# A change to a kernel

A Trainium2 kernel in raw Bass. Each change is traced through the code before it is run; then its result is given, and at the end why.

## The inputs

The reference program's inputs, by name, type and shape:

~~~text
x: float32 [6250, 256]
src: int32 [206250]
dst: int32 [206250]
edge_weight: float32 [206250]
L0_gnn_epsilon: float32 [1, 1]
L0_gnn_w1: float32 [512, 256]
L0_gnn_b1: float32 [512]
L0_gnn_g1: float32 [512]
L0_gnn_beta1: float32 [512]
L0_gnn_w2: float32 [256, 512]
L0_gnn_b2: float32 [256]
L0_gnn_g2: float32 [256]
L0_gnn_beta2: float32 [256]
L0_ffn_Wr: float32 [256, 8]
L0_ffn_br: float32 [8]
L0_ffn_ln_g: float32 [8, 256]
L0_ffn_ln_b: float32 [8, 256]
L0_ffn_W1: float32 [8, 256, 1024]
L0_ffn_b1: float32 [8, 1024]
L0_ffn_W2: float32 [8, 1024, 256]
L0_ffn_b2: float32 [8, 256]
~~~

## The kernel

This version passes the check below. Parts that the changes do not touch are left out, as marked.

~~~python
from contextlib import ExitStack
import concourse.bass as bass
from concourse import mybir
P = 128
F32 = mybir.dt.float32
I32 = mybir.dt.int32
ALU = mybir.AluOpType
ACT = mybir.ActivationFunctionType
AX_X = mybir.AxisListType.X
DVE = mybir.EngineType.DVE
LN_EPS = 1e-5
RING = 16
HALF = RING // 2
SELS = 4
GROUP = 7
ROUTED = 2
class Chain:
    def __init__(self, eng, sem):
        self.eng, self.sem, self.n, self.loop = eng, sem, 0, None
    def value(self):
        if self.loop is None:
            return self.n
        i, start, per = self.loop
        return i * per + self.n
    def __call__(self, ins):
        self.n += 1
        ins.then_inc(self.sem, 1)
        self.eng.wait_ge(self.sem, self.value())
    def enter(self, i, per):
        self.loop = (i, self.n, per)
    def leave(self, passes):
        _, start, per = self.loop
        assert self.n - start == per, (self.n - start, per)
        self.n, self.loop = start + per * passes, None
def gnn_moe(nc, x, src_rows, dst_rows, weight_rows, src_cols, dst_cols, weight_cols, epsilon,
            w1t, w2t, gnn_rows, g1t, beta1t, wr, br, ln_gt, ln_bt, expert_w1, expert_w2,
            expert_bias, consts, out):
    NODES, D = x.shape
    NT = NODES // P
    NG = NT // GROUP
# ... lines 41 to 53 stand in the diff
    slot_out = nc.dram_tensor("slot_outputs", (SLOT_TILES * P, D), F32, kind="Internal").ap()
    with ExitStack() as ctx:
        def sb(name, shape, dt=F32):
            return ctx.enter_context(nc.sbuf_tensor(name, shape, dt))
        def sem(name):
            return ctx.enter_context(nc.semaphore(name))
        region_a = sb("region_a", [P, E * DC * FF])
        region_b = sb("region_b", [P, E * FC * D])
        agg = sb("agg", [P, NT * D])
        const = sb("const", [P, 4 * P + 1])
        ident, before, iota, ones = (const[:, n * P:(n + 1) * P] for n in range(4))
        bank = [ctx.enter_context(nc.psum_tensor(f"bank{n}", [P, BOUND], F32)) for n in range(8)]
        xn = region_a[:, 0:NT * D]
        used = [0]
        def carve(n, dt=F32):
            at = used[0]
            used[0] += n
            assert used[0] <= E * FC * D
            view = region_b[:, at:at + n]
            return view if dt is F32 else view.bitcast(dt)
        w1_sb = sb("w1_sb", [P, DC * HID])
        w2_sb = sb("w2_sb", [P, HC * D])
        rows_sb = sb("rows_sb", [P, HID + 3 * D])
        b1_row, b2_row, g2_row, beta2_row = (rows_sb[:, a:b] for a, b in (
            (0, HID), (HID, HID + D), (HID + D, HID + 2 * D), (HID + 2 * D, HID + 3 * D)))
        small = sb("small", [P, 2 * HC + DC * E + E + 2 * E * DC + 1])
        at = 0
        views = []
        for width in (HC, HC, DC * E, E, E * DC, E * DC, 1):
            views.append(small[:, at:at + width])
            at += width
        g1_col, beta1_col, wr_sb, br_row, ln_g_col, ln_b_col, eps_col = views
        logits = sb("logits", [P, NT * E])
        share = sb("share", [P, ROUTED * NT])
# ... lines 88 to 96 stand in the diff
        staged = carve(RING, I32)
        border = carve(5 * P)
        border_rows = carve(3 * P)
        border_at = carve(1, I32)
# ... lines 101 to 120 stand in the diff
            at = used_agg[0]
            used_agg[0] += n
            assert used_agg[0] <= NT * D
            view = agg[:, at:at + n]
            return view if dt is F32 else view.bitcast(dt)
        x_in = carve_agg(2 * D).rearrange("p (r d) -> p r d", r=2)
        xt = carve_agg(2 * D).rearrange("p (r d) -> p r d", r=2)
        bias = carve_agg(2 * (FF + D)).rearrange("p (r d) -> p r d", r=2)
# ... lines 129 to 144 left out
        s_dstf = sem("dst_float_ready")
# ... lines 146 to 151 left out
        s_staged = sem("indices_staged")
        s_gather = [sem(f"gathered{n}") for n in range(RING)]
        s_select = sem("selection_ready")
        s_partial = sem("partial_sum_ready")
        s_added = sem("partial_sum_added")
        s_claimed = sem("slots_claimed")
# ... lines 158 to 166 stand in the diff
        s_z1, s_z1t, s_a1, s_m2, s_h2 = (sem(n) for n in ("z1_ready", "z1_turned", "act1_ready", "product2_ready", "product2_taken"))
        s_y, s_yt, s_yc, s_lg, s_lt = (sem(n) for n in ("y_ready", "y_turned", "y_copied", "logits_ready", "logits_taken"))
        s_shift, s_exp, s_both, s_count, s_routed = (sem(n) for n in ("shifted_ready", "exponentials_ready", "choice_ready", "counts_ready", "routing_ready"))
        s_row = sem("row_tile_staged")
        s_sent = [sem(f"rows_sent{k}") for k in range(GROUP)]
        s_wait = sem("pool_waited")
        s_settle = sem("dve_settled")
# ... lines 174 to 176 left out
        s_xt, s_xs, s_f1, s_hb, s_ht, s_ge, s_f2, s_ys = (sem(n) for n in (
# ... lines 178 to 184 left out
        s_sum = sem("sum_ready")
        s_out = sem("out_stored")
        block = ctx.enter_context(nc.Block())
        def group_rows(dram, g):
# ... lines 189 to 200 stand in the diff
            for g in range(NG):
                sp.wait_ge(s_xn, g + 1)
                sp.dma_start(group_rows(x_scratch, g), tiled(xn[:, g * GROUP * D:(g + 1) * GROUP * D])).then_inc(s_xn_stored, 16)
            params = ((w1_sb[:, :].rearrange("p (c n) -> p c n", c=DC), w1t.rearrange("(c p) n -> p c n", p=P)),
                      (w2_sb[:, :].rearrange("p (c n) -> p c n", c=HC), w2t.rearrange("(c p) n -> p c n", p=P)),
                      (rows_sb[:, :], gnn_rows.to_broadcast([P, HID + 3 * D])), (g1_col, g1t), (beta1_col, beta1t),
                      (wr_sb.rearrange("p (c n) -> p c n", c=DC), wr.rearrange("(c p) n -> p c n", p=P)),
                      (br_row, br.to_broadcast([P, E])), (ln_g_col, ln_gt), (ln_b_col, ln_bt),
                      (eps_col, epsilon.to_broadcast([P, 1])))
            for dst, src in params:
                sp.dma_start(dst, src).then_inc(s_param, 16)
# ... lines 212 to 234 stand in the diff
            def load_rows(j, r):
                sp.dma_start(x_in[:, r, :], slot_in[bass.ds(j * P, P), :]).then_inc(s_xin[r], 16)
# ... lines 237 to 260 stand in the diff
            with sp.Fori(0, NG - 1) as g:
                sp.wait_ge(s_sum, (g + 1) * GROUP)
                sp.dma_start(group_rows(out, g), tiled(x1_group)).then_inc(s_out, 16)
                sp.wait_ge(s_out, (g + 1) * 16)
                load_x1(g + 1)
            sp.wait_ge(s_sum, NT)
            sp.dma_start(group_rows(out, NG - 1), tiled(x1_group)).then_inc(s_out, 16)
            sp.wait_ge(s_out, 16 * NG)
        @block.scalar
        def _(act):
            for g in range(NG):
# ... lines 272 to 309 stand in the diff
                for half in range(2):
                    act.wait_ge(s_ht, j * 2 + half + 1)
                    nc.scalar.activation(hid_t[:, half * BOUND:(half + 1) * BOUND], bank[half][:, :], ACT.Gelu).then_inc(s_ge, 1)
            with act.Fori(0, PAIRS) as i:
# ... lines 314 to 317 left out
            def stage(g, first):
                if not first:
                    act.wait_ge(s_sum, g * GROUP)
                nc.scalar.copy(slot_stage.rearrange("p (c k) -> p c k", c=ROUTED),
                               place[:, :].rearrange("p (c t) -> p c t", c=ROUTED)[:, :, bass.ds(g * GROUP, GROUP)]).then_inc(s_idx, 1)
# ... lines 323 to 326 left out
        def _(pool):
            nc.gpsimd.memset(zeros[:, :], 0.0).then_inc(s_zero, 1)
            pool.wait_ge(s_border_at, 1)
            for n, rows in enumerate((src_rows, dst_rows, weight_rows)):
                dst = border_rows[:, n * P:(n + 1) * P]
                pool.indirect_dma_start(dst[0:NT - 1, :] if n == 2 else dst[0:NT - 1, :].bitcast(I32), None, rows,
                                        bass.IndirectOffsetOnAxis(ap=border_at[0:NT - 1, :], axis=0)).then_inc(s_border_rows, 16)
            pool.wait_ge(s_xn_stored, 16 * NG)
# ... lines 335 to 344 left out
            with pool.Fori(0, NG) as g:
                for k in range(GROUP):
                    pool.wait_ge(s_row, g * GROUP + k + 1)
                    pool.sem_inc(s_wait, 1)
                    for c in range(ROUTED):
                        at = place_stage[:, c * GROUP + k:c * GROUP + k + 1]
                        pool.indirect_dma_start(slot_in, bass.IndirectOffsetOnAxis(ap=at, axis=0), row_stage[:, k, :], None).then_inc(s_sent[k], 16)
            for r in range(2):
                pool.wait_ge(s_y_stored[r], 16 * ((SLOT_TILES + 1 - r) // 2))
            def fetch(g, first):
                pool.wait_ge(s_idx, g + 1)
                for k in range(GROUP):
                    if not first:
                        pool.wait_ge(s_sum, g * GROUP + k + 1 - GROUP)
                    pool.sem_inc(s_wait, 1)
                    for c, dst in enumerate((first_y, second_y)):
                        at = slot_stage[:, c * GROUP + k:c * GROUP + k + 1]
                        pool.indirect_dma_start(dst[:, k, :], None, slot_out, bass.IndirectOffsetOnAxis(ap=at, axis=0)).then_inc(s_pair[k], 16)
# ... lines 363 to 366 left out
        def _(pe):
            pe.sem_inc(s_partial, RING)
            pe.wait_ge(s_const, 16)
            pe.wait_ge(s_dstf, 1)
            CH = ET // 4
            for n in range(4):
                nc.tensor.matmul(bank[n][:, 0:CH], ones[0:1, :], dstf[0:1, n * CH:(n + 1) * CH], start=True, stop=True).then_inc(s_bcast, 1)
# ... lines 374 to 431 stand in the diff
            pe.wait_ge(s_weights, 32 * E)
            def turn_rows(j, r, m):
                pe.wait_ge(s_xin[r], m * 16 + 16)
                for c in range(DC):
                    ins = nc.tensor.transpose(bank[4][:, c * P:(c + 1) * P], x_in[:, r, c * P:(c + 1) * P], ident)
                ins.then_inc(s_xt, 1)
            def up(j, r, e):
                pe.wait_ge(s_xs, j + 1)
                for half in range(2):
                    for c in range(DC):
                        w = w1_all[:, bass.ds(e * (DC * FF) + (c * FF + half * BOUND), BOUND)]
                        ins = nc.tensor.matmul(bank[2 + half][:, :], xt[:, r, c * P:(c + 1) * P], w, start=(c == 0), stop=(c == DC - 1))
                    ins.then_inc(s_f1, 1)
            def turn_hidden(j):
                for half in range(2):
                    pe.wait_ge(s_hb, j * 2 + half + 1)
                    for c in range(4):
                        at = half * BOUND + c * P
                        ins = nc.tensor.transpose(bank[half][:, c * P:(c + 1) * P], hid[:, at:at + P], ident)
                    ins.then_inc(s_ht, 1)
            def down(j, e):
                for c in range(FC):
# ... lines 454 to 456 left out
                    ins = nc.tensor.matmul(bank[5][:, 0:D], hid_t[:, c * P:(c + 1) * P], w, start=(c == 0), stop=(c == FC - 1))
                ins.then_inc(s_f2, 1)
# ... lines 459 to 461 left out
            turn_rows(1, 1, 0)
            def slot_tile(j, r, m, e, e_next):
                turn_hidden(j)
                if e_next is not None:
# ... lines 466 to 473 stand in the diff
                for r in range(2):
                    slot_tile(i * 2 + r, r, i, e[r], e[r + 1])
            for j in range(2 * PAIRS, SLOT_TILES):
                e = [pe.value_load(tile_expert[0:1, n:n + 1], min_val=0, max_val=E - 1) for n in range(j, min(j + 2, SLOT_TILES))] + [None]
                slot_tile(j, j % 2, j // 2 if j + 2 < SLOT_TILES else None, e[0], e[1])
        @block.vector
        def _(dve):
# ... lines 481 to 497 stand in the diff
            border_of = const[0:NT - 1, 4 * P:4 * P + 1]
            chain(dve.tensor_scalar(junk, lo_f[0:NT - 1, :], border_of, None, ALU.is_lt))
            chain(dve.tensor_reduce(cnt, junk, AX_X, ALU.add))
            dve.tensor_scalar(dead, cnt, 0.5, 65536.0, ALU.is_lt, ALU.mult)
            dve.tensor_scalar(border_at[0:NT - 1, :], cnt, -1.0, 0.0, ALU.add, ALU.max).then_inc(s_border_at, 1)
            dve.wait_ge(s_border_rows, 48)
            chain(dve.tensor_scalar(base, border_of, -128.0, None, ALU.mult))
            dve.tensor_copy(border[0:NT - 1, 0:P], border_rows[0:NT - 1, 0:P].bitcast(I32))
            dve.tensor_copy(border[0:NT - 1, 2 * P:3 * P], border_rows[0:NT - 1, 2 * P:3 * P])
            chain(dve.tensor_scalar(base, base, dead, None, ALU.add))
            dve.tensor_scalar(border[0:NT - 1, P:2 * P], border_rows[0:NT - 1, P:2 * P].bitcast(I32), base, None, ALU.add).then_inc(s_border_in, 1)
# ... lines 509 to 518 stand in the diff
                for k in range(GROUP):
                    t = g * GROUP + k
                    ins = dve.bn_stats(stats[:, k * 6:k * 6 + 6], xn[:, t * D:(t + 1) * D])
                chain(ins)
                for k in range(GROUP):
                    ins = dve.bn_aggr(moments[:, 2 * k:2 * k + 2], stats[:, k * 6:k * 6 + 6])
                chain(ins)
                dve.tensor_scalar(moments[:, 1::2], moments[:, 1::2], LN_EPS, None, ALU.add).then_inc(s_sqrt_in, 1)
                dve.wait_ge(s_sqrt, g + 1)
                chain(dve.reciprocal(rstd[:, :], rstd[:, :]))
                for k in range(GROUP):
                    t = g * GROUP + k
                    ins = dve.tensor_scalar(xn[:, t * D:(t + 1) * D], xn[:, t * D:(t + 1) * D], moments[:, 2 * k:2 * k + 1],
                                            rstd[:, k:k + 1], ALU.subtract, ALU.mult)
                ins.then_inc(s_xn, 1)
            dve.sem_inc(s_plan, 1)
            def build_select(n, k):
                dve.tensor_scalar(select[:, k % SELS, :], iota, rel_sb[:, bass.ds(n, 1)], wgt_sb[:, bass.ds(n, 1)],
# ... lines 537 to 623 stand in the diff
            def over_experts(per_tok):
                return per_tok.rearrange("p (t e) -> p t e", e=1).to_broadcast([P, NT, E])
            def over_tokens(per_e):
                return per_e.rearrange("p (t e) -> p t e", t=1).to_broadcast([P, NT, E])
            top, total, key_top, denom = per_token
            chain(dve.tensor_reduce(top, te(logits[:, :]), AX_X, ALU.max))
            dve.tensor_tensor(te(work), te(logits[:, :]), over_experts(top), ALU.subtract).then_inc(s_shift, 1)
# ... lines 631 to 645 left out
            dve.tensor_tensor(both, onehot0, onehot1, ALU.add).then_inc(s_both, 1)
# ... lines 647 to 687 left out
            def stage_rows(g, first):
                for k in range(GROUP):
# ... lines 690 to 693 left out
                    dve.tensor_copy(row_stage[:, k, :], agg[:, bass.ds((g * GROUP + k) * D, D)]).then_inc(s_row, 1)
# ... lines 695 to 698 left out
            def scale_rows(j, r, e):
                dve.wait_ge(s_xt, j + 1)
                for c in range(DC):
                    at = bass.ds(e * DC + c, 1)
                    ins = dve.tensor_scalar(xt[:, r, c * P:(c + 1) * P], bank[4][:, c * P:(c + 1) * P], ln_g_col[:, at], ln_b_col[:, at], ALU.mult, ALU.add)
                ins.then_inc(s_xs, 1)
            def add_bias(j, r, m):
                dve.wait_ge(s_bias[r], m * 16 + 16)
                for half in range(2):
                    cols = slice(half * BOUND, (half + 1) * BOUND)
                    dve.wait_ge(s_f1, j * 2 + half + 1)
                    dve.tensor_tensor(hid[:, cols], bank[2 + half][:, :], bias[:, r, cols], ALU.add).then_inc(s_hb, 1)
            def take_output(j, r):
                dve.wait_ge(s_y_free, j + 1)
# ... lines 713 to 718 stand in the diff
            scale_rows(1, 1, e1)
            def slot_tile(j, r, m, m_next, e_after):
                if m_next is not None:
                    add_bias(j + 1, 1 - r, m_next)
                if e_after is not None:
                    scale_rows(j + 2, r, e_after)
                take_output(j, r)
            with dve.Fori(0, PAIRS) as i:
                _, e = nc.values_load_multi_w_load_instructions(tile_expert[0:1, bass.ds(i * 2, 4)], engines=[DVE], min_val=0, max_val=E - 1)
# ... lines 728 to 732 left out
            with dve.Fori(0, NG) as g:
                dve.wait_ge(s_x1g, g * 16 + 16)
                for k in range(GROUP):
                    dve.wait_ge(s_pair[k], g * (16 * ROUTED) + 16 * ROUTED)
                    cols = slice(k * D, (k + 1) * D)
                    for c, y in enumerate((first_y, second_y)):
                        ins = dve.scalar_tensor_tensor(out=x1_group[:, cols], in0=y[:, k, :], scalar=share[:, bass.ds(g * GROUP + (c * NT + k), 1)],
                                                       in1=x1_group[:, cols], op0=ALU.mult, op1=ALU.add)
                        if c == 0:
                            ins.then_inc(s_half, 1)
                            dve.wait_ge(s_half, g * GROUP + k + 1)
                    ins.then_inc(s_sum, 1)
# ... lines 745 to 749 left out
    N, D = inp["x"].shape
# ... lines 751 to 754 left out
    tiles = -(-edges // (P * RING)) * RING
# ... lines 756 to 759 left out
    src, dst, wgt = rows(inp["src"], 0), rows(inp["dst"], nodes - 1), rows(inp["edge_weight"], 0)
# ... lines 761 to 784 left out
~~~

## The check

Each version is built for the chip and then run in the instruction-level simulator with its race detector on. The run must end, and the outputs must be finite and agree with the reference within bounds. A version can fail by a data race, a semaphore race, a deadlock, NaN or inf, wrong values, a read of memory that it has not written, or a refusal by the build. The simulator fills memory that was never written with NaN and refuses most reads of bytes that still belong to an earlier tile.

## Change 1, to the kernel above

~~~diff
--- before.py
+++ after.py
@@ -41,13 +41,14 @@
     ET = src_rows.shape[0]
     STEPS = ET + NT - 1
     PASSES = STEPS // RING
+    BORDER_PASSES = (NT - 1) // RING
     HID = w1t.shape[1]
     DC, HC = D // P, HID // P
     E, _, FF = expert_w1.shape
     FC = FF // P
     SLOT_TILES = (ROUTED * NODES + E * (P - 1)) // P
     BOUND = 512
-    assert ET % RING == 0 and STEPS % RING == 0 and NG * GROUP == NT and D == 256 and FF == 1024
+    assert ET % RING == 0 and (NT - 1) % RING == 0 and NG * GROUP == NT and D == 256 and FF == 1024
     x_scratch = nc.dram_tensor("normed_nodes", (NODES, D), F32, kind="Internal").ap()
     x1_scratch = nc.dram_tensor("after_gnn", (NODES, D), F32, kind="Internal").ap()
     slot_in = nc.dram_tensor("slot_inputs", (SLOT_TILES * P, D), F32, kind="Internal").ap()
@@ -88,9 +89,9 @@
         place = sb("place", [P, ROUTED * NT], I32)
         tile_expert = sb("tile_expert", [P, P], I32)
         zeros = sb("zeros", [P, D])
-        COLS = STEPS + 4
+        COLS = STEPS + RING
         src_sb, lo_sb = carve(COLS, I32), carve(COLS, I32)
-        rel_sb, wgt_sb, dstf = carve(COLS), carve(COLS), carve(COLS)
+        rel_sb, wgt_sb, dstf = carve(COLS), carve(COLS), carve(ET)
         dst_sb = carve(ET, I32)
         gathered = carve(RING * D).rearrange("p (r d) -> p r d", r=RING)
         select = carve(SELS * P).rearrange("p (r d) -> p r d", r=SELS)
@@ -101,20 +102,20 @@
         stats = carve(GROUP * 6)
         moments = carve(GROUP * 2)
         rstd = carve(GROUP)
+        at = NT * D
+        views = []
+        for width in (HID, HID, D, D, D, D, D, D, 6, 2, 1):
+            views.append(region_a[:, at:at + width])
+            at += width
+        hidden, act1t, h0, h0t, second, x_tile, normed, yt, n_stats, n_moments, n_rstd = views
+        assert at <= E * DC * FF
         used[0] = 0
-        x_group, hidden, second = carve(GROUP * D), carve(GROUP * HID), carve(GROUP * D)
-        normed = carve(GROUP * D)
-        h0 = carve(2 * D).rearrange("p (r d) -> p r d", r=2)
-        h0t = carve(2 * D).rearrange("p (r d) -> p r d", r=2)
-        act1t = carve(2 * HID).rearrange("p (r d) -> p r d", r=2)
-        yt = carve(2 * D).rearrange("p (r d) -> p r d", r=2)
-        g_stats, g_moments, g_rstd = carve(GROUP * 6), carve(GROUP * 2), carve(GROUP)
         scores, onehot0, onehot1, both, work, running, other = (carve(NT * E) for _ in range(7))
         per_token = [carve(NT) for _ in range(4)]
         ahead = [carve(E) for _ in range(5)]
         ends = carve(P * E)
         expert_f = carve(P)
-        row_stage = second.rearrange("p (k d) -> p k d", k=GROUP)
+        row_stage = carve(GROUP * D).rearrange("p (k d) -> p k d", k=GROUP)
         place_stage = carve(GROUP * ROUTED, I32)
         used_agg = [0]
         def carve_agg(n, dt=F32):
@@ -158,9 +159,9 @@
         s_param = sem("parameters_loaded")
         s_zero = sem("zero_tile_ready")
         s_cleared = sem("slots_cleared")
-        s_xg = sem("x_group_loaded")
-        s_xg_free = sem("x_group_used")
-        s_x1 = sem("x1_group_ready")
+        s_xg = sem("x_tile_loaded")
+        s_x1 = sem("x1_ready")
+        s_node = sem("node_layer_step")
         s_x1_stored = sem("x1_stored")
         s_h0, s_h0t, s_h0c, s_m1, s_h1 = (sem(n) for n in ("h0_ready", "h0_turned", "h0_copied", "product1_ready", "product1_taken"))
         s_var, s_dev = sem("group_variance_ready"), sem("group_deviation_ready")
@@ -189,12 +190,12 @@
             return dram[bass.ds(g * (GROUP * P), GROUP * P), :].rearrange("(t p) d -> p t d", p=P)
         def tiled(view):
             return view.rearrange("p (t d) -> p t d", d=D)
-        PER_GROUP = 15
+        PER_TILE = 17
         LOOKED = 2
         PAIRS = (SLOT_TILES - LOOKED) // 2
         @block.sync
         def _(sp):
-            for src, dst in ((dst_cols, dst_sb[:, 0:ET]), (src_cols, src_sb[:, 0:ET]), (weight_cols, wgt_sb[:, 0:ET])):
+            for src, dst in ((dst_cols, dst_sb), (src_cols, src_sb[:, NT - 1:STEPS]), (weight_cols, wgt_sb[:, NT - 1:STEPS])):
                 sp.dma_start(dst, src).then_inc(s_edges, 16)
             sp.dma_start(const[:, :], consts).then_inc(s_const, 16)
             sp.dma_start(tiled(xn), x.rearrange("(t p) d -> p t d", p=P)).then_inc(s_x, 16)
@@ -212,23 +213,24 @@
             sp.wait_ge(s_zero, 1)
             sp.dma_start(slot_in.rearrange("(t p) d -> p t d", p=P),
                          zeros[:, :].rearrange("p (t d) -> p t d", t=1).to_broadcast([P, SLOT_TILES, D])).then_inc(s_cleared, 16)
-            sp.wait_ge(s_added, SELS + STEPS)
-            sp.dma_start(tiled(x_group), group_rows(x, 0)).then_inc(s_xg, 16)
-            with sp.Fori(0, NG - 1) as g:
-                sp.wait_ge(s_x1, g + 1)
-                sp.dma_start(group_rows(x1_scratch, g), tiled(x_group)).then_inc(s_x1_stored, 16)
-                sp.wait_ge(s_x1_stored, (g + 1) * 16)
-                sp.wait_ge(s_xg_free, g + 1)
-                sp.dma_start(tiled(x_group), group_rows(x, g + 1)).then_inc(s_xg, 16)
-            sp.wait_ge(s_x1, NG)
-            sp.dma_start(group_rows(x1_scratch, NG - 1), tiled(x_group)).then_inc(s_x1_stored, 16)
+            def node_rows(dram, t):
+                return dram[bass.ds(t * P, P), :]
+            sp.dma_start(x_tile, node_rows(x, 0)).then_inc(s_xg, 16)
+            with sp.Fori(0, NT - 1) as t:
+                sp.wait_ge(s_x1, t + 1)
+                sp.dma_start(node_rows(x1_scratch, t), x_tile).then_inc(s_x1_stored, 16)
+                sp.wait_ge(s_x1_stored, t * 16 + 16)
+                sp.wait_ge(s_y, t + 1)
+                sp.dma_start(x_tile, node_rows(x, t + 1)).then_inc(s_xg, 16)
+            sp.wait_ge(s_x1, NT)
+            sp.dma_start(node_rows(x1_scratch, NT - 1), x_tile).then_inc(s_x1_stored, 16)
             sp.wait_ge(s_routed, 1)
             for e in range(E):
                 sp.dma_start(w1_all[:, e * DC * FF:(e + 1) * DC * FF].rearrange("p (c n) -> p c n", c=DC),
                              expert_w1[e].rearrange("(c p) n -> p c n", p=P)).then_inc(s_weights, 16)
             for k in range(GROUP):
                 sp.wait_ge(s_sent[k], 16 * ROUTED * NG)
-            sp.wait_ge(s_x1_stored, 16 * NG)
+            sp.wait_ge(s_x1_stored, 16 * NT)
             for e in range(E):
                 sp.dma_start(w2_all[:, e * FC * D:(e + 1) * FC * D].rearrange("p (c n) -> p c n", c=FC),
                              expert_w2[e].rearrange("(c p) n -> p c n", p=P)).then_inc(s_weights, 16)
@@ -237,24 +239,30 @@
             def load_bias(j, r):
                 e = sp.value_load(tile_expert[0:1, bass.ds(j, 1)], min_val=0, max_val=E - 1)
                 sp.dma_start(bias[:, r, :], expert_bias[bass.ds(e, 1), :].to_broadcast([P, FF + D])).then_inc(s_bias[r], 16)
-            def slot_tile(j, r, m, more):
-                if more:
-                    sp.wait_ge(s_xt, j + 1)
-                    load_rows(j + LOOKED, r)
-                sp.wait_ge(s_ys, j + 1)
+            AHEAD = 2 * LOOKED
+            def slot_tile(j, r, m):
+                load_more = not isinstance(j, int) or j + AHEAD < SLOT_TILES
+                if load_more:
+                    sp.wait_ge(s_xt, j + LOOKED + 1)
+                    load_rows(j + AHEAD, r)
+                sp.wait_ge(s_ys, j + 2)
                 sp.dma_start(slot_out[bass.ds(j * P, P), :], y_sb[:, r, :]).then_inc(s_y_stored[r], 16)
-                if more:
+                if load_more or j + LOOKED < SLOT_TILES:
                     load_bias(j + LOOKED, r)
                 sp.wait_ge(s_y_stored[r], m * 16 + 16)
                 sp.sem_inc(s_y_free, 1)
             for j in range(LOOKED):
                 load_rows(j, j)
                 load_bias(j, j)
-            with sp.Fori(0, PAIRS) as i:
+            for j in range(LOOKED):
+                sp.wait_ge(s_xt, j + 1)
+                load_rows(j + LOOKED, j)
+            SP_PAIRS = (SLOT_TILES - AHEAD) // 2
+            with sp.Fori(0, SP_PAIRS) as i:
                 for r in range(2):
-                    slot_tile(i * 2 + r, r, i, True)
-            for j in range(2 * PAIRS, SLOT_TILES):
-                slot_tile(j, j % 2, j // 2, j + LOOKED < SLOT_TILES)
+                    slot_tile(i * 2 + r, r, i)
+            for j in range(2 * SP_PAIRS, SLOT_TILES):
+                slot_tile(j, j % 2, j // 2)
             def load_x1(g):
                 sp.dma_start(tiled(x1_group), group_rows(x1_scratch, g)).then_inc(s_x1g, 16)
             load_x1(0)
@@ -272,38 +280,56 @@
                 act.wait_ge(s_sqrt_in, g + 1)
                 nc.scalar.activation(rstd[:, :], moments[:, 1::2], ACT.Sqrt).then_inc(s_sqrt, 1)
             act.wait_ge(s_plan, 1)
-            with act.Fori(0, PASSES) as i:
+            act.wait_ge(s_param, 160)
+            def stage_indices(i, h, first=False):
+                if not first:
+                    act.wait_ge(s_partial, i * RING + (h + 1) * HALF)
+                nc.scalar.copy(staged[:, h * HALF:(h + 1) * HALF],
+                               src_sb[:, bass.ds(i * RING + h * HALF, HALF)]).then_inc(s_staged, 1)
+            def deviation(t, n):
+                act.wait_ge(s_var, t * 4 + n + 1)
+                nc.scalar.activation(n_rstd, n_moments[:, 1:2], ACT.Sqrt).then_inc(s_dev, 1)
+            def node_tile(t):
+                act.wait_ge(s_h0t, t + 1)
+                nc.scalar.copy(h0t, bank[4][:, 0:D]).then_inc(s_h0c, 1)
+                deviation(t, 0)
+                yield
+                act.wait_ge(s_z1t, t + 1)
+                for c in range(HC):
+                    ins = nc.scalar.activation(act1t[:, c * P:(c + 1) * P], bank[6][:, c * P:(c + 1) * P], ACT.Relu,
+                                               bias=beta1_col[:, c:c + 1], scale=g1_col[:, c:c + 1])
+                ins.then_inc(s_a1, 1)
+                deviation(t, 1)
+                deviation(t, 2)
+                act.wait_ge(s_yt, t + 1)
+                nc.scalar.copy(yt, bank[4][:, 0:D]).then_inc(s_yc, 1)
+                deviation(t, 3)
+                yield
+            for h in range(2):
+                stage_indices(0, h, True)
+            with act.Fori(0, BORDER_PASSES) as i:
                 for h in range(2):
-                    act.wait_ge(s_partial, i * RING + (h + 1) * HALF)
-                    nc.scalar.copy(staged[:, h * HALF:(h + 1) * HALF],
-                                   src_sb[:, bass.ds(i * RING + h * HALF, HALF)]).then_inc(s_staged, 1)
-            act.wait_ge(s_param, 160)
-            with act.Fori(0, NG) as g:
-                def deviation(n):
-                    act.wait_ge(s_var, g * 4 + n + 1)
-                    nc.scalar.activation(g_rstd, g_moments[:, 1::2], ACT.Sqrt).then_inc(s_dev, 1)
-                for k in range(GROUP):
-                    act.wait_ge(s_h0t, g * GROUP + k + 1)
-                    if k >= 2:
-                        act.wait_ge(s_m1, g * GROUP + k - 1)
-                    nc.scalar.copy(h0t[:, k % 2, :], bank[k % 2][:, 0:D]).then_inc(s_h0c, 1)
-                deviation(0)
-                for k in range(GROUP):
-                    act.wait_ge(s_z1t, g * GROUP + k + 1)
-                    if k >= 2:
-                        act.wait_ge(s_m2, g * GROUP + k - 1)
-                    for c in range(HC):
-                        ins = nc.scalar.activation(act1t[:, k % 2, c * P:(c + 1) * P], bank[4 + k % 2][:, c * P:(c + 1) * P], ACT.Relu,
-                                                   bias=beta1_col[:, c:c + 1], scale=g1_col[:, c:c + 1])
-                    ins.then_inc(s_a1, 1)
-                deviation(1)
-                deviation(2)
-                for k in range(GROUP):
-                    act.wait_ge(s_yt, g * GROUP + k + 1)
-                    if k >= 2:
-                        act.wait_ge(s_lg, g * GROUP + k - 1)
-                    nc.scalar.copy(yt[:, k % 2, :], bank[k % 2][:, 0:D]).then_inc(s_yc, 1)
-                deviation(3)
+                    stage_indices(i + 1, h)
+            tiles_done = act.alloc_register("tiles_done_act")
+            act.reg_mov(tiles_done, 0)
+            with act.Fori(BORDER_PASSES, PASSES) as i:
+                complete = act.value_load(lo_sb[0:1, bass.ds(i * RING, 1)], min_val=0, max_val=NT)
+                with act.If_lt(tiles_done, complete):
+                    part = node_tile(act.snap(tiles_done, min_val=0, max_val=NT - 1))
+                    for h in range(2):
+                        next(part)
+                        stage_indices(i + 1, h)
+                    for _ in part:
+                        pass
+                    act.reg_add(tiles_done, tiles_done, 1)
+                with act.Else():
+                    for h in range(2):
+                        stage_indices(i + 1, h)
+            with act.Fori(0, NT):
+                with act.If_lt(tiles_done, NT):
+                    for _ in node_tile(act.snap(tiles_done, min_val=0, max_val=NT - 1)):
+                        pass
+                    act.reg_add(tiles_done, tiles_done, 1)
             act.wait_ge(s_shift, 1)
             nc.scalar.activation(scores, work, ACT.Exp).then_inc(s_exp, 1)
             def slot_tile(j):
@@ -374,58 +400,64 @@
             pe.wait_ge(s_border_in, 1)
             for n in range(3):
                 nc.tensor.transpose(bank[4 + n][:, 0:NT - 1], border[0:NT - 1, n * P:(n + 1) * P], ident[0:NT - 1, 0:NT - 1]).then_inc(s_border_t, 1)
-            with pe.Fori(0, PASSES) as i:
+            def turn(dst, src, chunks):
+                for c in range(chunks):
+                    ins = nc.tensor.transpose(dst[:, c * P:(c + 1) * P], src[:, c * P:(c + 1) * P], ident)
+                return ins
+            def product(dst, left, right, chunks, n):
+                for c in range(chunks):
+                    ins = nc.tensor.matmul(dst, left[:, c * P:(c + 1) * P], right[:, c * n:(c + 1) * n], start=(c == 0), stop=(c == chunks - 1))
+                return ins
+            def sum_step(i, k):
+                pe.wait_ge(s_select, i * RING + k + 1)
+                pe.wait_ge(s_gather[k], i * 16 + 16)
+                pe.wait_ge(s_added, i * RING + k + 1)
+                nc.tensor.matmul(bank[k % SELS][:, 0:D], select[:, k % SELS, :], gathered[:, k, :], start=True, stop=True).then_inc(s_partial, 1)
+            def node_tile(t):
+                pe.wait_ge(s_h0, t + 1)
+                turn(bank[4], h0, DC).then_inc(s_h0t, 1)
+                yield
+                pe.wait_ge(s_h0c, t + 1)
+                product(bank[5][:, 0:HID], h0t, w1_sb, DC, HID).then_inc(s_m1, 1)
+                for _ in range(4):
+                    yield
+                pe.wait_ge(s_z1, t + 1)
+                turn(bank[6], hidden, HC).then_inc(s_z1t, 1)
+                for _ in range(2):
+                    yield
+                pe.wait_ge(s_a1, t + 1)
+                product(bank[7][:, 0:D], act1t, w2_sb, HC, D).then_inc(s_m2, 1)
+                for _ in range(7):
+                    yield
+                pe.wait_ge(s_y, t + 1)
+                turn(bank[4], normed, DC).then_inc(s_yt, 1)
+                yield
+                pe.wait_ge(s_yc, t + 1)
+                product(bank[5][:, 0:E], yt, wr_sb, DC, E).then_inc(s_lg, 1)
+            pe.wait_ge(s_param, 160)
+            with pe.Fori(0, BORDER_PASSES) as i:
                 for k in range(RING):
-                    pe.wait_ge(s_select, i * RING + k + 1)
-                    pe.wait_ge(s_gather[k], i * 16 + 16)
-                    pe.wait_ge(s_added, i * RING + k + 1)
-                    nc.tensor.matmul(bank[k % SELS][:, 0:D], select[:, k % SELS, :], gathered[:, k, :], start=True, stop=True).then_inc(s_partial, 1)
-            pe.wait_ge(s_param, 160)
-            with pe.Fori(0, NG) as g:
-                def turn(dst, src, chunks):
-                    for c in range(chunks):
-                        ins = nc.tensor.transpose(dst[:, c * P:(c + 1) * P], src[:, c * P:(c + 1) * P], ident)
-                    return ins
-                def product(dst, left, right, chunks, n):
-                    for c in range(chunks):
-                        ins = nc.tensor.matmul(dst, left[:, c * P:(c + 1) * P], right[:, c * n:(c + 1) * n], start=(c == 0), stop=(c == chunks - 1))
-                    return ins
-                for k in range(GROUP + 1):
-                    if k < GROUP:
-                        pe.wait_ge(s_h0, g * GROUP + k + 1)
-                        if k >= 2:
-                            pe.wait_ge(s_h0c, g * GROUP + k - 1)
-                        turn(bank[k % 2], h0[:, k % 2, :], DC).then_inc(s_h0t, 1)
-                    if k >= 1:
-                        n = k - 1
-                        pe.wait_ge(s_h0c, g * GROUP + n + 1)
-                        if n >= 2:
-                            pe.wait_ge(s_h1, g * GROUP + n - 1)
-                        product(bank[2 + n % 2][:, 0:HID], h0t[:, n % 2, :], w1_sb, DC, HID).then_inc(s_m1, 1)
-                for k in range(GROUP + 1):
-                    if k < GROUP:
-                        pe.wait_ge(s_z1, g * GROUP + k + 1)
-                        if k >= 2:
-                            pe.wait_ge(s_a1, g * GROUP + k - 1)
-                        turn(bank[4 + k % 2], hidden[:, k * HID:(k + 1) * HID], HC).then_inc(s_z1t, 1)
-                    if k >= 1:
-                        n = k - 1
-                        pe.wait_ge(s_a1, g * GROUP + n + 1)
-                        if n >= 2:
-                            pe.wait_ge(s_h2, g * GROUP + n - 1)
-                        product(bank[6 + n % 2][:, 0:D], act1t[:, n % 2, :], w2_sb, HC, D).then_inc(s_m2, 1)
-                for k in range(GROUP + 1):
-                    if k < GROUP:
-                        pe.wait_ge(s_y, g * GROUP + k + 1)
-                        if k >= 2:
-                            pe.wait_ge(s_yc, g * GROUP + k - 1)
-                        turn(bank[k % 2], normed[:, k * D:(k + 1) * D], DC).then_inc(s_yt, 1)
-                    if k >= 1:
-                        n = k - 1
-                        pe.wait_ge(s_yc, g * GROUP + n + 1)
-                        if n >= 2:
-                            pe.wait_ge(s_lt, g * GROUP + n - 1)
-                        product(bank[2 + n % 2][:, 0:E], yt[:, n % 2, :], wr_sb, DC, E).then_inc(s_lg, 1)
+                    sum_step(i, k)
+            tiles_done = pe.alloc_register("tiles_done_pe")
+            pe.reg_mov(tiles_done, 0)
+            with pe.Fori(BORDER_PASSES, PASSES) as i:
+                complete = pe.value_load(lo_sb[0:1, bass.ds(i * RING, 1)], min_val=0, max_val=NT)
+                with pe.If_lt(tiles_done, complete):
+                    part = node_tile(pe.snap(tiles_done, min_val=0, max_val=NT - 1))
+                    for k in range(RING):
+                        sum_step(i, k)
+                        next(part, None)
+                    for _ in part:
+                        pass
+                    pe.reg_add(tiles_done, tiles_done, 1)
+                with pe.Else():
+                    for k in range(RING):
+                        sum_step(i, k)
+            with pe.Fori(0, NT):
+                with pe.If_lt(tiles_done, NT):
+                    for _ in node_tile(pe.snap(tiles_done, min_val=0, max_val=NT - 1)):
+                        pass
+                    pe.reg_add(tiles_done, tiles_done, 1)
             pe.wait_ge(s_both, 1)
             nc.tensor.matmul(bank[0][:, 0:NT * E], before, both, start=True, stop=True).then_inc(s_count, 1)
             nc.tensor.matmul(bank[1][:, 0:NT * E], ones, both, start=True, stop=True).then_inc(s_count, 1)
@@ -466,8 +498,7 @@
                     up(j + 1, 1 - r, e_next)
                 if m is not None:
                     turn_rows(j + 2, r, m + 1)
-                if m is None:
-                    pe.wait_ge(s_ys, j)
+                pe.wait_ge(s_ys, j + 1)
                 down(j, e)
             with pe.Fori(0, PAIRS) as i:
                 _, e = nc.values_load_multi_w_load_instructions(tile_expert[0:1, bass.ds(i * 2, 4)], engines=[mybir.EngineType.PE], min_val=0, max_val=E - 1)
@@ -481,17 +512,17 @@
             chain = Chain(dve, s_dve)
             GE = NT * E
             dve.wait_ge(s_edges, 48)
-            dve.tensor_copy(dstf[:, 0:ET], dst_sb[:, 0:ET]).then_inc(s_dstf, 1)
-            dve.memset(src_sb[:, ET:COLS], 0)
+            dve.tensor_copy(dstf, dst_sb).then_inc(s_dstf, 1)
+            dve.memset(src_sb[:, STEPS:COLS], 0)
             dve.memset(agg[:, :], 0.0)
             CH = ET // 4
             for n in range(4):
                 dve.wait_ge(s_bcast, n + 1)
-                chain(dve.tensor_copy(lo_sb[:, n * CH:(n + 1) * CH], bank[n][:, 0:CH]))
-            chain(dve.tensor_scalar(lo_sb[:, 0:ET], lo_sb[:, 0:ET], 7, None, ALU.arith_shift_right))
+                chain(dve.tensor_copy(lo_sb[:, NT - 1 + n * CH:NT - 1 + (n + 1) * CH], bank[n][:, 0:CH]))
+            chain(dve.tensor_scalar(lo_sb[:, NT - 1:STEPS], lo_sb[:, NT - 1:STEPS], 7, None, ALU.arith_shift_right))
             lo_f = gathered[:, 0:7, :].rearrange("p r d -> p (r d)")[:, 0:ET]
-            chain(dve.tensor_copy(lo_f, lo_sb[:, 0:ET]))
-            chain(dve.scalar_tensor_tensor(out=rel_sb[:, 0:ET], in0=lo_f, scalar=-128.0, in1=dstf[:, 0:ET], op0=ALU.mult, op1=ALU.add))
+            chain(dve.tensor_copy(lo_f, lo_sb[:, NT - 1:STEPS]))
+            chain(dve.scalar_tensor_tensor(out=rel_sb[:, NT - 1:STEPS], in0=lo_f, scalar=-128.0, in1=dstf, op0=ALU.mult, op1=ALU.add))
             junk = gathered[:, 7:14, :].rearrange("p r d -> p (r d)")[0:NT - 1, 0:ET]
             cnt, base, dead = (border[0:NT - 1, 3 * P + n:3 * P + n + 1] for n in range(3))
             dve.wait_ge(s_const, 16)
@@ -509,10 +540,10 @@
             dve.wait_ge(s_border_t, 3)
             dve.memset(rel_sb[:, STEPS:COLS], 0.0)
             dve.memset(wgt_sb[:, STEPS:COLS], 0.0)
-            dve.tensor_scalar(lo_sb[:, ET:STEPS], iota[:, 0:NT - 1], 1.0, None, ALU.add)
-            dve.tensor_copy(src_sb[:, ET:STEPS], bank[4][:, 0:NT - 1])
-            dve.tensor_copy(rel_sb[:, ET:STEPS], bank[5][:, 0:NT - 1])
-            chain(dve.tensor_copy(wgt_sb[:, ET:STEPS], bank[6][:, 0:NT - 1]))
+            dve.tensor_scalar(lo_sb[:, 0:NT - 1], iota[:, 0:NT - 1], 1.0, None, ALU.add)
+            dve.tensor_copy(src_sb[:, 0:NT - 1], bank[4][:, 0:NT - 1])
+            dve.tensor_copy(rel_sb[:, 0:NT - 1], bank[5][:, 0:NT - 1])
+            chain(dve.tensor_copy(wgt_sb[:, 0:NT - 1], bank[6][:, 0:NT - 1]))
             dve.sem_inc(s_added, SELS)
             dve.wait_ge(s_x, 16)
             for g in range(NG):
@@ -537,87 +568,90 @@
                                   ALU.is_equal, ALU.mult).then_inc(s_select, 1)
             for n in range(SELS - 1):
                 build_select(n, n)
-            with dve.Fori(0, PASSES) as i:
-                _, tiles = nc.values_load_multi_w_load_instructions(lo_sb[0:1, bass.ds(i * RING, RING)], engines=[DVE], min_val=0, max_val=NT - 1,
-                                                                    skip_runtime_bounds_check_because="node numbers are below the padded count")
+            def sum_step(i, k, tile):
+                dve.wait_ge(s_partial, i * RING + k + RING)
+                build_select(i * RING + k + SELS - 1, k + SELS - 1)
+                dve.wait_ge(s_added, i * RING + k + SELS)
+                dve.wait_ge(s_partial, i * RING + k + RING + 1)
+                rows = agg[:, bass.ds(tile * D, D)]
+                dve.tensor_tensor(rows, rows, bank[k % SELS][:, 0:D], ALU.add).then_inc(s_added, 1)
+            def node_tile(t):
+                own = Chain(dve, s_node)
+                own.enter(t, PER_TILE)
+                def moments_of(view):
+                    own(dve.bn_stats(n_stats, view))
+                    dve.sem_inc(s_settle, 1)
+                    own(dve.bn_aggr(n_moments, n_stats))
+                    dve.tensor_scalar(n_moments[:, 1:2], n_moments[:, 1:2], LN_EPS, None, ALU.add).then_inc(s_var, 1)
+                def normalise(dst, src, n):
+                    dve.wait_ge(s_dev, t * 4 + n + 1)
+                    own(dve.reciprocal(n_rstd, n_rstd))
+                    return dve.tensor_scalar(dst, src, n_moments[:, 0:1], n_rstd, ALU.subtract, ALU.mult)
+                cols = bass.ds(t * D, D)
+                dve.wait_ge(s_added, SELS)
+                dve.scalar_tensor_tensor(out=h0, in0=xn[:, cols], scalar=eps_col, in1=agg[:, cols], op0=ALU.mult, op1=ALU.add).then_inc(s_h0, 1)
+                for _ in range(3):
+                    yield
+                dve.wait_ge(s_m1, t + 1)
+                own(dve.tensor_tensor(hidden, bank[5][:, 0:HID], b1_row, ALU.add))
+                moments_of(hidden)
+                yield
+                normalise(hidden, hidden, 0).then_inc(s_z1, 1)
+                for _ in range(5):
+                    yield
+                dve.wait_ge(s_m2, t + 1)
+                own(dve.tensor_tensor(second, bank[7][:, 0:D], b2_row, ALU.add))
+                moments_of(second)
+                yield
+                own(normalise(second, second, 1))
+                own(dve.tensor_tensor(second, second, g2_row, ALU.mult))
+                yield
+                own(dve.tensor_tensor(second, second, beta2_row, ALU.add))
+                dve.wait_ge(s_xg, t * 16 + 16)
+                dve.scalar_tensor_tensor(out=x_tile, in0=second, scalar=0.0, in1=x_tile, op0=ALU.max, op1=ALU.add).then_inc(s_x1, 1)
+                yield
+                dve.wait_ge(s_x1, t + 1)
+                moments_of(x_tile)
+                yield
+                normalise(normed, x_tile, 2).then_inc(s_y, 1)
+                dve.wait_ge(s_y, t + 1)
+                moments_of(normed)
+                yield
+                yield
+                normalise(agg[:, cols], normed, 3)
+                dve.wait_ge(s_lg, t + 1)
+                dve.tensor_tensor(logits[:, bass.ds(t * E, E)], bank[5][:, 0:E], br_row, ALU.add).then_inc(s_lt, 1)
+                assert own.n == PER_TILE, own.n
+            def tiles_of(i):
+                return nc.values_load_multi_w_load_instructions(
+                    lo_sb[0:1, bass.ds(i * RING, RING)], engines=[DVE], min_val=0, max_val=NT - 1,
+                    skip_runtime_bounds_check_because="node numbers are below the padded count")[1]
+            dve.wait_ge(s_param, 160)
+            with dve.Fori(0, BORDER_PASSES) as i:
+                tiles = tiles_of(i)
                 for k in range(RING):
-                    dve.wait_ge(s_partial, i * RING + k + RING)
-                    build_select(i * RING + k + SELS - 1, k + SELS - 1)
-                    dve.wait_ge(s_added, i * RING + k + SELS)
-                    dve.wait_ge(s_partial, i * RING + k + RING + 1)
-                    rows = agg[:, bass.ds(tiles[k] * D, D)]
-                    dve.tensor_tensor(rows, rows, bank[k % SELS][:, 0:D], ALU.add).then_inc(s_added, 1)
+                    sum_step(i, k, tiles[k])
+            tiles_done = dve.alloc_register("tiles_done_dve")
+            dve.reg_mov(tiles_done, 0)
+            with dve.Fori(BORDER_PASSES, PASSES) as i:
+                tiles = tiles_of(i)
+                with dve.If_lt(tiles_done, tiles[0]):
+                    part = node_tile(dve.snap(tiles_done, min_val=0, max_val=NT - 1))
+                    for k in range(RING):
+                        sum_step(i, k, tiles[k])
+                        next(part, None)
+                    for _ in part:
+                        pass
+                    dve.reg_add(tiles_done, tiles_done, 1)
+                with dve.Else():
+                    for k in range(RING):
+                        sum_step(i, k, tiles[k])
             dve.wait_ge(s_added, SELS + STEPS)
-            dve.wait_ge(s_param, 160)
-            with dve.Fori(0, NG) as g:
-                chain.enter(g, PER_GROUP)
-                base_tile = g * GROUP
-                def settle():
-                    dve.sem_inc(s_settle, 1)
-                def node_stats(buf, width, n):
-                    for k in range(GROUP):
-                        ins = dve.bn_stats(g_stats[:, k * 6:k * 6 + 6], buf[:, k * width:(k + 1) * width])
-                    finish_stats(ins, n)
-                def finish_stats(ins, n):
-                    chain(ins)
-                    settle()
-                    for k in range(GROUP):
-                        ins = dve.bn_aggr(g_moments[:, 2 * k:2 * k + 2], g_stats[:, k * 6:k * 6 + 6])
-                    chain(ins)
-                    dve.tensor_scalar(g_moments[:, 1::2], g_moments[:, 1::2], LN_EPS, None, ALU.add).then_inc(s_var, 1)
-                    dve.wait_ge(s_dev, g * 4 + n + 1)
-                    chain(dve.reciprocal(g_rstd, g_rstd))
-                def normalise(dst, src, k):
-                    return dve.tensor_scalar(dst, src, g_moments[:, 2 * k:2 * k + 1], g_rstd[:, k:k + 1], ALU.subtract, ALU.mult)
-                for k in range(GROUP + 1):
-                    if k < GROUP:
-                        if k >= 2:
-                            dve.wait_ge(s_h0t, base_tile + k - 1)
-                        cols = bass.ds((base_tile + k) * D, D)
-                        dve.scalar_tensor_tensor(out=h0[:, k % 2, :], in0=xn[:, cols], scalar=eps_col, in1=agg[:, cols],
-                                                 op0=ALU.mult, op1=ALU.add).then_inc(s_h0, 1)
-                    if k >= 1:
-                        n = k - 1
-                        dve.wait_ge(s_m1, base_tile + n + 1)
-                        dve.tensor_tensor(hidden[:, n * HID:(n + 1) * HID], bank[2 + n % 2][:, 0:HID], b1_row, ALU.add).then_inc(s_h1, 1)
-                dve.wait_ge(s_h1, base_tile + GROUP)
-                node_stats(hidden, HID, 0)
-                for k in range(GROUP):
-                    cols = slice(k * HID, (k + 1) * HID)
-                    normalise(hidden[:, cols], hidden[:, cols], k).then_inc(s_z1, 1)
-                for k in range(GROUP):
-                    dve.wait_ge(s_m2, base_tile + k + 1)
-                    dve.tensor_tensor(second[:, k * D:(k + 1) * D], bank[6 + k % 2][:, 0:D], b2_row, ALU.add).then_inc(s_h2, 1)
-                dve.wait_ge(s_h2, base_tile + GROUP)
-                node_stats(second, D, 1)
-                for k in range(GROUP):
-                    cols = slice(k * D, (k + 1) * D)
-                    ins = normalise(second[:, cols], second[:, cols], k)
-                chain(ins)
-                def spread(row):
-                    return row.rearrange("p (t d) -> p t d", t=1).to_broadcast([P, GROUP, D])
-                chain(dve.tensor_tensor(tiled(second), tiled(second), spread(g2_row), ALU.mult))
-                chain(dve.tensor_tensor(tiled(second), tiled(second), spread(beta2_row), ALU.add))
-                dve.wait_ge(s_xg, g * 16 + 16)
-                dve.scalar_tensor_tensor(out=x_group, in0=second, scalar=0.0, in1=x_group, op0=ALU.max, op1=ALU.add).then_inc(s_x1, 1)
-                dve.wait_ge(s_x1, g + 1)
-                node_stats(x_group, D, 2)
-                for k in range(GROUP):
-                    cols = slice(k * D, (k + 1) * D)
-                    normalise(normed[:, cols], x_group[:, cols], k).then_inc(s_y, 1)
-                dve.wait_ge(s_y, base_tile + GROUP)
-                dve.sem_inc(s_xg_free, 1)
-                for k in range(GROUP):
-                    t = base_tile + k
-                    dve.bn_stats(g_stats[:, k * 6:k * 6 + 6], normed[:, k * D:(k + 1) * D])
-                    dve.wait_ge(s_lg, t + 1)
-                    ins = dve.tensor_tensor(logits[:, bass.ds(t * E, E)], bank[2 + k % 2][:, 0:E], br_row, ALU.add)
-                    ins.then_inc(s_lt, 1)
-                finish_stats(dve.engine_nop(), 3)
-                for k in range(GROUP):
-                    t = base_tile + k
-                    normalise(agg[:, bass.ds(t * D, D)], normed[:, k * D:(k + 1) * D], k)
-            chain.leave(NG)
+            with dve.Fori(0, NT):
+                with dve.If_lt(tiles_done, NT):
+                    for _ in node_tile(dve.snap(tiles_done, min_val=0, max_val=NT - 1)):
+                        pass
+                    dve.reg_add(tiles_done, tiles_done, 1)
             dve.wait_ge(s_lt, NT)
             def te(view):
                 return view.rearrange("p (t e) -> p t e", e=E)
@@ -713,6 +747,7 @@
                 dve.wait_ge(s_f2, j + 1)
                 dve.tensor_tensor(y_sb[:, r, :], bank[5][:, 0:D], bias[:, r, FF:FF + D], ALU.add).then_inc(s_ys, 1)
             dve.sem_inc(s_y_free, 2)
+            dve.sem_inc(s_ys, 1)
             e0, e1 = (dve.value_load(tile_expert[0:1, n:n + 1], min_val=0, max_val=E - 1) for n in range(2))
             scale_rows(0, 0, e0)
             add_bias(0, 0, 0)
~~~

### Trace

1. The diff, in order.
- Header: `BORDER_PASSES`, and the assert becomes `(NT - 1) % RING == 0`.
- `COLS = STEPS + RING`; `dstf` shrinks to ET.
- Node-phase buffers become single tiles carved from `region_a` behind `xn`; `row_stage` gets its own carve in `region_b`.
- `s_xg_free` is removed and `s_node` added; `PER_TILE = 17`.
- SP: edge columns move to offset NT-1, x1 is stored and x loaded one tile at a time, and the slot phase loads rows four tiles ahead.
- ACT, PE, DVE: border passes run first, then edge passes with one node tile interleaved under `If_lt`, then a tail.
- PE `down` always waits `s_ys >= j + 1`; DVE pre-increments `s_ys`.

2. Column layout. `lo_sb`, `src_sb`, `rel_sb` and `wgt_sb` hold borders in 0..NT-2 and edges in NT-1..STEPS-1. The edge DMAs of `src_cols` and `weight_cols`, the bank copies and the shift all use the new offset. The tail STEPS..COLS-1 is memset in `src_sb`, `rel_sb` and `wgt_sb`. `build_select` reaches STEPS+2, and `stage_indices(PASSES, 1)` reads to STEPS+15 = COLS-1, so every one of these reads is of written columns. Space in the first carve goes from 5(STEPS+4)+ET to 4(STEPS+16)+2ET, a change of 44-(NT-1). With NT = 49 that is four columns fewer.

3. Is a tile complete when a node pass takes it? `tiles_done < lo[i*RING]` means every later edge column starts in a higher tile, and spills over a border were handled in the first passes. The previous pass's adds are closed by `dve.wait_ge(s_added, i * RING + k + SELS)` at k = 0, which runs before the first `next(part)`. All three engines read the same `lo_sb` word, so their branches agree. Tile NT-1 never satisfies the test and runs in the tail.

4. Chain count on `s_node`. Four `moments_of` give 8, four reciprocals give 4, the hidden and second adds give 2, and normalise, g2 and beta2 on `second` give 3. The total is 17 = `PER_TILE`, so values t*17+n are exact.

5. Can the interleaving hang?
- DVE segments: h0 at k=0, m1 awaited at k=3, z1 at k=4, m2 awaited at k=9, x1 at k=11, y at k=13, lg awaited at k=15.
- PE segments: h0 turn at k=0, m1 at k=1, z1 turn at k=5, m2 at k=7, y turn at k=14, lg at k=15.
- PE sum k needs select k, built in DVE step k-3, and add k-3. DVE step k needs partial k.
- z1 (DVE 4) needs partial 4, which PE issues before segment 5. y (DVE 13) needs partial 13, before PE segment 14.
- ACT: deviation 0 needs DVE 3; staging half 0 needs partial k=7, issued before PE waits for a1. The second half waits for the whole pass, after deviation 3.
No cycle appears.

6. PSUM. Bank 4 takes h0 and normed turns, separated by `s_h0c` and `s_yc`. Bank 5 takes product1 then logits: `s_y` follows the hidden read. Product1 of t+1 follows `s_h0` of t+1, which DVE raises after its logits read on a queue the Trainium skill's PSUM page calls strict FIFO. Banks 6 and 7 are read before `s_a1` and before `second` is normalised. Banks 0..3 serve the sums only.

7. `n_rstd`: ACT's deviation 3 needs `s_var` from `moments_of(normed)`, issued after `dve.wait_ge(s_y, t + 1)`, so normalise 2 has read it. Deviation 2 comes after the chained normalise 1.

8. Second carve in `region_b`: does it overwrite `src_sb` while ACT stages the extra pass? ACT finishes that copy before its tail tile, and DVE cannot leave the tail without that tile's `s_dev`. Ordered.

9. `x_tile` in the loop: SP stores after `s_x1`, waits `s_x1_stored >= t*16+16` and `s_y >= t+1`, then reloads. Trips t=0 to NT-2 are guarded on both counts.

10. The last store: `sp.dma_start(node_rows(x1_scratch, NT - 1), x_tile)` reads `x_tile`, now in `region_a`. Which SP lines follow? `sp.wait_ge(s_routed, 1)`, then the writes of `w1_all` for all e, and only then `sp.wait_ge(s_x1_stored, 16 * NT)`. In the old code `x_group` lay in `region_b`, so that late wait, before `w2_all`, sufficed.

11. Do the bytes overlap? The definition of `w1_all` is left out, but `region_a` has exactly E*DC*FF columns, the span the e loop writes, and `region_b` has E*FC*D, the span of `w2_all`. With `assert at <= E * DC * FF`, `x_tile` lies inside the written span. For NT=49, HID=512, E=8, it is columns 14336..14591, the start of expert 7's 14336..16383.

12. Does anything order that store with the load? `s_routed` comes from DVE's routing, which needs `s_lt` and `s_both`, not the store. An unprinted wait on `s_x1_stored` is unchanged from code whose maximum was 16*NG, below 16*NT, so it cannot cover the final increment. In the loop the last waited value is 16*(NT-1). Issue order on SP does not substitute: the Trainium skill's DMA page says nothing orders DMAs across the 16 engines and names the completion semaphore as the author's ordering. The read of `x_tile` and the write of weights are unordered.

13. Remaining slot phase. Loading tile j+4 waits `s_xt >= j+3`, meaning tile j+2 in that slot was turned; PE turns j+2 in `slot_tile(j)` before `down(j)`. `s_ys` starts at 1, so PE's j+1 means output j-1 was taken, and SP's j+2 means output j is ready. With 105 slot tiles, 50 pairs leave 100..104, and only j=100 loads 104. No fault.

14. Weighing: the arithmetic and handshakes close. The open place is the last x1 store from `region_a` against the `w1_all` load, unordered on every schedule although routing makes a real clash in time unlikely. A detector that follows orderings should report a data race. The remaining doubt is whether two DMAs of the same SP queue are taken as ordered for a read followed by a write.

Verdict before the run: it fails with a data race (chance of passing: 24 in 100).

### Result

The version passed the check.

## Why change 1 passed

A near version failed with a data race:

~~~text
PsumBankConflict: PSUM bank conflict (core 0): PE WRITE(bank5) and the earlier DVE READ(bank5) both use PSUM bank 5, partitions 0-31, and nothing orders them: the earlier instruction is DVE instruction #5007 and engine PE is only synchronized with DVE instructions through #5006.
Prior Instruction I-4254 : DVE TensorTensor wait:S[down_ready]>=R[DVE_tmp_4209] out=[dt.float32@agg_set+5632:[[12544, 128], [1, 256]]] in=[dt.float32@bank5_set:[[512, 128], [1, 256]], dt.float32@agg_set+2048:[[12544, 128], [1, 256]]] op=AluOpType.add  update:S[down_biased]++1
[cut]
~~~

From that version to this one:

~~~diff
--- before.py
+++ after.py
@@ -246,5 +246,5 @@
                     sp.wait_ge(s_xt, j + LOOKED + 1)
                     load_rows(j + AHEAD, r)
-                sp.wait_ge(s_ys, j + 1)
+                sp.wait_ge(s_ys, j + 2)
                 sp.dma_start(slot_out[bass.ds(j * P, P), :], y_sb[:, r, :]).then_inc(s_y_stored[r], 16)
                 if load_more or j + LOOKED < SLOT_TILES:
@@ -499,6 +499,5 @@
                 if m is not None:
                     turn_rows(j + 2, r, m + 1)
-                if m is None:
-                    pe.wait_ge(s_ys, j)
+                pe.wait_ge(s_ys, j + 1)
                 down(j, e)
             with pe.Fori(0, PAIRS) as i:
@@ -749,4 +748,5 @@
                 dve.tensor_tensor(y_sb[:, r, :], bank[5][:, 0:D], bias[:, r, FF:FF + D], ALU.add).then_inc(s_ys, 1)
             dve.sem_inc(s_y_free, 2)
+            dve.sem_inc(s_ys, 1)
             e0, e1 = (dve.value_load(tile_expert[0:1, n:n + 1], min_val=0, max_val=E - 1) for n in range(2))
             scale_rows(0, 0, e0)
~~~

The change most easily breaks at PSUM bank 5 in the slot phase. `down(j, e)` overwrites `bank[5]`, which `take_output(j - 1)` must already have read.

In the kernel before the change, the load order protected this on every in-loop trip. SP issued `load_rows(j + LOOKED, r)` only after `slot_tile(j-1)` had waited for `s_ys >= j`, so PE's `turn_rows(j + 2, ...)` implied that output j-1 was taken. `AHEAD` moves that load two slot tiles earlier. PE's other waits on DVE, `s_hb` and `s_xs`, are met by DVE instructions issued before `take_output(j-1)`.

The near version kept `if m is None:` and so had no `s_ys` wait in PE's loop. Its message shows a PE write of bank 5 unordered with an earlier DVE read. PE is synchronized through #5006 but not #5007, the 256-column add. Its operand at column 2048 of `agg` is `bias[:, 0, FF:FF + D]`, so it is the add of `take_output`.

Here `dve.sem_inc(s_ys, 1)` makes output n raise the count to n+2. `pe.wait_ge(s_ys, j + 1)` therefore passes at once for j=0 and afterwards means that output j-1 was read. SP's `j + 2` means that output j is ready. The rule is in the message and in the PSUM page: two engines' accesses to one bank and quadrant need ordering.

The trace in hindsight. Step 12 went wrong. It took the last `x_tile` store and the `w1_all` load as unordered because nothing orders DMAs across the 16 engines. The other half of that DMA page went unused: within one queue of one engine, once a later descriptor completes, the earlier one has finished reading. This pair is a read followed by a write, both issued by SP. Both have 128 as the slowest dimension on each side, so by the page's 128-partition swizzle a partition's bytes go through the same engine. The run reports no race on the pair. That the detector accepts it for this reason is likely, and no run isolates it. Whether the page's sentence is a full guarantee on the chip is also not run.

Step 13 read the `s_ys` counts correctly but never named bank 5 or asked which order the earlier row loads had removed. Step 6 listed bank 5 for the node phase only. Step 5 is off by one: `s_added` starts at `SELS`, so PE's sum k needs add k-4, the last one to read that bank, and not add k-3; the finding of no cycle stands. Comparing the old `load_rows(j + LOOKED, r)` with the new `AHEAD` load would have shown the real risk and the line closing it.

To carry over. When a load is issued further ahead, list what its old place ordered indirectly, such as a PSUM bank's reuse, and find the explicit wait that replaces it. For two DMAs on one queue, treat a read followed by a write separately from a write followed by a read.
